# Linear-attention context phase: per-quadrant context matmuls, a double-buffered K/V tile with in-place ReLU, and one lagged context step per strip

A Trainium2 kernel in raw Bass, reviewed for correctness before it was run.

## The reference

~~~python
import numpy as np
import jax
import jax.numpy as jnp
def _softmax(x, axis=-1):
    return jax.nn.softmax(x, axis=axis)
def _gelu(x):
    return jax.nn.gelu(x, approximate=True)
def _silu(x):
    return jax.nn.silu(x)
def _sigmoid(x):
    return jax.nn.sigmoid(x)
def _layernorm(x, axis=-1, eps=1e-05):
    m = jnp.mean(x, axis=axis, keepdims=True)
    v = jnp.var(x, axis=axis, keepdims=True)
    return (x - m) / jnp.sqrt(v + eps)
def _scatter_add(tgt, idx, src, axis=0):
    return tgt.at[idx].add(src)
def _segment_sum(src, seg, n):
    return jax.ops.segment_sum(src, seg, n)
kernel_name = 'mk_conv_preact_d2_conv_nchw256_r2_c597e8'
def setup_inputs(seed: int=0):
    np.random.seed(seed)
    _w = jnp.asarray
    def _rec_inputs():
        import jax
        import jax.numpy as jnp
        _gk = jax.random.key(seed)
        x = -8.268e-05 + 0.9999 * jax.random.normal(jax.random.fold_in(_gk, 1), (4, 128, 112, 112), jnp.float32)
        return x
    x = _rec_inputs()
    def _L0_conv_setup():
        import jax, jax.numpy as jnp
        import numpy as np
        WIN = 8
        HEADS = 8
        LN_EPS = 1e-05
        key = jax.random.key(seed)
        ks = jax.random.split(key, 4)
        B, C, H, W = (4, 128, 112, 112)
        x = jax.random.normal(ks[0], (B, C, H, W), jnp.float32)
        ln_gamma = jnp.ones((C,), jnp.float32)
        ln_beta = jnp.zeros((C,), jnp.float32)
        s_in = float(np.sqrt(6.0 / (C + 3 * C)))
        w_qkv = jax.random.uniform(ks[1], (3 * C, C), jnp.float32, -s_in, s_in)
        b_qkv = jnp.zeros((3 * C,), jnp.float32)
        s_out = float(np.sqrt(6.0 / (C + C)))
        w_out = jax.random.uniform(ks[2], (C, C), jnp.float32, -s_out, s_out)
        b_out = jnp.zeros((C,), jnp.float32)
        return {'x': x, 'ln_gamma': ln_gamma, 'ln_beta': ln_beta, 'w_qkv': w_qkv, 'b_qkv': b_qkv, 'w_out': w_out, 'b_out': b_out}
    _L0_conv_all = _L0_conv_setup()
    _L0_conv_in = {k: v for k, v in _L0_conv_all.items() if k in ('ln_gamma', 'ln_beta', 'w_qkv', 'b_qkv', 'w_out', 'b_out')}
    del _L0_conv_all
    def _L1_conv_setup():
        import jax, jax.numpy as jnp
        import numpy as np
        B, C, H, W = (8, 128, 32, 32)
        NH = 8
        CM = 1024
        EPS = 1e-05
        def _repbn(x, g, b, m, v, alpha):
            bn = (x - m) * jax.lax.rsqrt(v + EPS) * g + b
            return bn + alpha * x
        key = jax.random.key(seed)
        ks = jax.random.split(key, 16)
        n = lambda k, s: jax.random.normal(k, s, dtype=jnp.float32) * 0.02
        return {'x': jax.random.normal(ks[0], (B, C, H, W), dtype=jnp.float32), 'Wqkv': n(ks[1], (C, 3 * C)), 'bqkv': n(ks[2], (3 * C,)), 'dw_w': n(ks[3], (C, 1, 3, 3)), 'dw_b': n(ks[4], (C,)), 'Wproj': n(ks[5], (C, C)), 'bproj': n(ks[6], (C,)), 'bn1_g': jnp.ones((C,), jnp.float32), 'bn1_b': jnp.zeros((C,), jnp.float32), 'bn1_m': n(ks[7], (C,)), 'bn1_v': jax.random.uniform(ks[8], (C,), dtype=jnp.float32) + 0.5, 'alpha1': jnp.ones((1,), jnp.float32), 'Wfc1': n(ks[9], (C, CM)), 'bfc1': n(ks[10], (CM,)), 'Wfc2': n(ks[11], (CM, C)), 'bfc2': n(ks[12], (C,)), 'bn2_g': jnp.ones((C,), jnp.float32), 'bn2_b': jnp.zeros((C,), jnp.float32), 'bn2_m': n(ks[13], (C,)), 'bn2_v': jax.random.uniform(ks[14], (C,), dtype=jnp.float32) + 0.5, 'alpha2': jnp.ones((1,), jnp.float32)}
    _L1_conv_all = _L1_conv_setup()
    _L1_conv_in = {k: v for k, v in _L1_conv_all.items() if k in ('Wqkv', 'bqkv', 'dw_w', 'dw_b', 'Wproj', 'bproj', 'bn1_g', 'bn1_b', 'bn1_m', 'bn1_v', 'alpha1', 'Wfc1', 'bfc1', 'Wfc2', 'bfc2', 'bn2_g', 'bn2_b', 'bn2_m', 'bn2_v', 'alpha2')}
    del _L1_conv_all
    return {'x': x, 'L0_conv_ln_gamma': _L0_conv_in['ln_gamma'], 'L0_conv_ln_beta': _L0_conv_in['ln_beta'], 'L0_conv_w_qkv': _L0_conv_in['w_qkv'], 'L0_conv_b_qkv': _L0_conv_in['b_qkv'], 'L0_conv_w_out': _L0_conv_in['w_out'], 'L0_conv_b_out': _L0_conv_in['b_out'], 'L1_conv_Wqkv': _L1_conv_in['Wqkv'], 'L1_conv_bqkv': _L1_conv_in['bqkv'], 'L1_conv_dw_w': _L1_conv_in['dw_w'], 'L1_conv_dw_b': _L1_conv_in['dw_b'], 'L1_conv_Wproj': _L1_conv_in['Wproj'], 'L1_conv_bproj': _L1_conv_in['bproj'], 'L1_conv_bn1_g': _L1_conv_in['bn1_g'], 'L1_conv_bn1_b': _L1_conv_in['bn1_b'], 'L1_conv_bn1_m': _L1_conv_in['bn1_m'], 'L1_conv_bn1_v': _L1_conv_in['bn1_v'], 'L1_conv_alpha1': _L1_conv_in['alpha1'], 'L1_conv_Wfc1': _L1_conv_in['Wfc1'], 'L1_conv_bfc1': _L1_conv_in['bfc1'], 'L1_conv_Wfc2': _L1_conv_in['Wfc2'], 'L1_conv_bfc2': _L1_conv_in['bfc2'], 'L1_conv_bn2_g': _L1_conv_in['bn2_g'], 'L1_conv_bn2_b': _L1_conv_in['bn2_b'], 'L1_conv_bn2_m': _L1_conv_in['bn2_m'], 'L1_conv_bn2_v': _L1_conv_in['bn2_v'], 'L1_conv_alpha2': _L1_conv_in['alpha2']}
def reference(x, L0_conv_ln_gamma, L0_conv_ln_beta, L0_conv_w_qkv, L0_conv_b_qkv, L0_conv_w_out, L0_conv_b_out, L1_conv_Wqkv, L1_conv_bqkv, L1_conv_dw_w, L1_conv_dw_b, L1_conv_Wproj, L1_conv_bproj, L1_conv_bn1_g, L1_conv_bn1_b, L1_conv_bn1_m, L1_conv_bn1_v, L1_conv_alpha1, L1_conv_Wfc1, L1_conv_bfc1, L1_conv_Wfc2, L1_conv_bfc2, L1_conv_bn2_g, L1_conv_bn2_b, L1_conv_bn2_m, L1_conv_bn2_v, L1_conv_alpha2):
    import jax
    import jax.numpy as jnp
    def _L0_conv_ref(x, ln_gamma, ln_beta, w_qkv, b_qkv, w_out, b_out):
        import jax, jax.numpy as jnp
        import numpy as np
        WIN = 8
        HEADS = 8
        LN_EPS = 1e-05
        B, C, H, W = x.shape
        w = WIN
        h = HEADS
        d = C // h
        T = w * w
        xb = jnp.transpose(x, (0, 2, 3, 1))
        win = xb.reshape(B, H // w, w, W // w, w, C)
        win = win.transpose(0, 1, 3, 2, 4, 5).reshape(-1, T, C)
        mu = jnp.mean(win, axis=-1, keepdims=True)
        var = jnp.var(win, axis=-1, keepdims=True)
        xn = (win - mu) * jax.lax.rsqrt(var + LN_EPS) * ln_gamma + ln_beta
        qkv = xn @ w_qkv.T + b_qkv
        q, k, v = jnp.split(qkv, 3, axis=-1)
        def to_heads(t):
            return t.reshape(t.shape[0], T, h, d).transpose(0, 2, 1, 3)
        q, k, v = (to_heads(q), to_heads(k), to_heads(v))
        scale = 1.0 / np.sqrt(d)
        scores = jnp.einsum('nhqd,nhkd->nhqk', q * scale, k)
        attn = jax.nn.softmax(scores, axis=-1)
        o = jnp.einsum('nhqk,nhkd->nhqd', attn, v)
        o = o.transpose(0, 2, 1, 3).reshape(-1, T, C)
        o = o @ w_out.T + b_out
        out = o.reshape(B, H // w, W // w, w, w, C)
        out = out.transpose(0, 1, 3, 2, 4, 5).reshape(B, H, W, C)
        return jnp.transpose(out, (0, 3, 1, 2))
    def _L1_conv_ref(x, Wqkv, bqkv, dw_w, dw_b, Wproj, bproj, bn1_g, bn1_b, bn1_m, bn1_v, alpha1, Wfc1, bfc1, Wfc2, bfc2, bn2_g, bn2_b, bn2_m, bn2_v, alpha2):
        import jax, jax.numpy as jnp
        import numpy as np
        B, C, H, W = (8, 128, 32, 32)
        NH = 8
        CM = 1024
        EPS = 1e-05
        def _repbn(x, g, b, m, v, alpha):
            bn = (x - m) * jax.lax.rsqrt(v + EPS) * g + b
            return bn + alpha * x
        b, c, h, w = x.shape
        n = h * w
        hd = c // NH
        scale = hd ** (-0.5)
        t = x.reshape(b, c, n).transpose(0, 2, 1)
        qkv = (t @ Wqkv + bqkv).reshape(b, n, 3, NH, hd).transpose(2, 0, 3, 1, 4)
        q, k, v = (qkv[0], qkv[1], qkv[2])
        q = jax.nn.relu(q) * scale
        k = jax.nn.relu(k)
        ctx = jnp.einsum('bhnd,bhne->bhde', k, v)
        out = jnp.einsum('bhnd,bhde->bhne', q, ctx)
        out = out.transpose(0, 2, 1, 3).reshape(b, n, c)
        img = out.transpose(0, 2, 1).reshape(b, c, h, w)
        img = jax.lax.conv_general_dilated(img, dw_w, (1, 1), 'SAME', feature_group_count=c)
        img = img + dw_b[None, :, None, None]
        out = img.reshape(b, c, n).transpose(0, 2, 1)
        out = out @ Wproj + bproj
        t = _repbn(t + out, bn1_g, bn1_b, bn1_m, bn1_v, alpha1)
        ff = jax.nn.gelu(t @ Wfc1 + bfc1, approximate=False) @ Wfc2 + bfc2
        t = _repbn(t + ff, bn2_g, bn2_b, bn2_m, bn2_v, alpha2)
        return t.transpose(0, 2, 1).reshape(b, c, h, w)
    def _gn(v, G=32, eps=1e-05):
        B_, C_, H_, W_ = v.shape
        g = v.reshape(B_, G, C_ // G, H_, W_)
        m = jnp.mean(g, axis=(2, 3, 4), keepdims=True)
        s = jnp.var(g, axis=(2, 3, 4), keepdims=True)
        return ((g - m) / jnp.sqrt(s + eps)).reshape(v.shape)
    def _ln_c(v, eps=1e-06):
        m = jnp.mean(v, axis=1, keepdims=True)
        s = jnp.var(v, axis=1, keepdims=True)
        return (v - m) / jnp.sqrt(s + eps)
    def _ln_t(v, eps=1e-05):
        m = jnp.mean(v, axis=-1, keepdims=True)
        s = jnp.var(v, axis=-1, keepdims=True)
        return (v - m) / jnp.sqrt(s + eps)
    def _to_tokens(v):
        B_, C_, H_, W_ = v.shape
        return v.reshape(B_, C_, H_ * W_).transpose(0, 2, 1)
    def _from_tokens(t, like):
        B_, C_, H_, W_ = like.shape
        return t.transpose(0, 2, 1).reshape(B_, C_, H_, W_)
    x = x + _L0_conv_ref(_gn(x), L0_conv_ln_gamma, L0_conv_ln_beta, L0_conv_w_qkv, L0_conv_b_qkv, L0_conv_w_out, L0_conv_b_out)
    x = x + _L1_conv_ref(_gn(x), L1_conv_Wqkv, L1_conv_bqkv, L1_conv_dw_w, L1_conv_dw_b, L1_conv_Wproj, L1_conv_bproj, L1_conv_bn1_g, L1_conv_bn1_b, L1_conv_bn1_m, L1_conv_bn1_v, L1_conv_alpha1, L1_conv_Wfc1, L1_conv_bfc1, L1_conv_Wfc2, L1_conv_bfc2, L1_conv_bn2_g, L1_conv_bn2_b, L1_conv_bn2_m, L1_conv_bn2_v, L1_conv_alpha2)
    return x
_drawn_inputs = setup_inputs
def setup_inputs(seed=0):
    import zlib
    import numpy as np
    out = dict(_drawn_inputs(seed))
    spreads = {'L0_conv_ln_gamma': (1.0, 0.6),
     'L0_conv_ln_beta': (0.0, 0.1),
     'L0_conv_b_qkv': (0.0, 0.1),
     'L0_conv_b_out': (0.0, 0.1),
     'L1_conv_bn1_g': (1.0, 0.2),
     'L1_conv_bn1_b': (0.0, 0.1),
     'L1_conv_bn2_g': (1.0, 0.2),
     'L1_conv_bn2_b': (0.0, 0.398)}
    factors = {'L1_conv_dw_b': 8.0,
     'L1_conv_bproj': 3.263,
     'L1_conv_bn1_m': 6.448,
     'L1_conv_bfc1': 8.0,
     'L1_conv_bfc2': 7.736,
     'L1_conv_bn2_m': 8.0}
    for name, (base, spread) in spreads.items():
        noise = np.random.default_rng([zlib.crc32(name.encode()), seed]).standard_normal(out[name].shape)
        drawn = base * np.exp(spread * noise) if base else spread * noise
        out[name] = jnp.asarray(drawn.astype(out[name].dtype))
    for name, factor in factors.items():
        out[name] = (out[name] * factor).astype(out[name].dtype)
    return out
~~~

## The kernel before

This version passed the check below.

Parts that the change does not touch are left out, as marked.

~~~python
from contextlib import ExitStack
import numpy as np
import concourse.bass as bass
from concourse import mybir
F32 = mybir.dt.float32
BF16 = mybir.dt.bfloat16
F32R = mybir.dt.float32r
ALU = mybir.AluOpType
ACT = mybir.ActivationFunctionType
AX = mybir.AxisListType
P = 128
NIMG, C, H, W = 4, 128, 112, 112
HW = H * W
WIN, NH, HD = 8, 8, 16
STRIP_ROWS = WIN
STRIPS = H // STRIP_ROWS
STRIP = STRIP_ROWS * W
GROUP_PAIRS = (4, 3)
GROUP_FIRST = (0, 4)
GROUPS = 2 * STRIPS
NG = NIMG * GROUPS
QUADS = 4
VCOLS = 2 * (HD + 1)
BLOCK_ROWS = 4
BLOCK = BLOCK_ROWS * W
BLOCKS = H // BLOCK_ROWS
NB = NIMG * BLOCKS
CM = 1024
NF = CM // P
QUADS_D = BLOCKS // 4
GN_STRIP = 12
GN_LEAD = 3
SPLIT_J = (0, 2, 3, 5)
NS = len(SPLIT_J)
WHOLE_J = tuple(j for j in range(NF) if j not in SPLIT_J)
FC1_BANKS = 4
FC2_LAG = 4
CTX_LAG = 2
QW = W + 2
RING = 4 * BLOCK_ROWS + 2
KV_CHUNKS = ((0, 2), (2, 2), (4, 2), (6, 1))
TAPS = [(dy, dx) for dy in range(3) for dx in range(3)]
NTAP = len(TAPS)
GN_EPS, LN_EPS, BN_EPS = 1e-5, 1e-5, 1e-5
VEC = ["gamma", "beta", "bq", "bk", "bout", "dwb", "bproj", "g1", "b1", "m1", "v1", "a1", "bfc2",
       "g2", "b2", "m2", "v2", "a2", "mask_lo", "mask_hi", "bv", "blq"]
NVEC = len(VEC)
WMATS = ["wq", "wk", "wv", "wout", "lwq", "lwk", "lwv", "wproj"]
CMATS = ["ident", "gmat", "cmask", "bias_lk", "bias_lv"]
def build(nc, x_d, vec_d, fc1b_d, dw_d, wm_d, cm_d, w1_d, w2_d, sel_d, out_d):
    with ExitStack() as ctx:
        def sb(name, shape, dt=F32, stack=ctx):
            return stack.enter_context(nc.sbuf_tensor(name, shape, dt))
        def sem(name):
            return ctx.enter_context(nc.semaphore(name))
        x1_d = nc.dram_tensor("x1", (NIMG, C, HW), F32, kind="Internal").ap()
        ximg = sb("ximg", [P, HW])
        vec = sb("vec", [P, NVEC])
        fc1b = sb("fc1b", [P, NF])
        dw = sb("dw", [P, 9])
        wm = sb("wm", [P, len(WMATS), P])
        cm = sb("cm", [P, len(CMATS), P])
        w1s = [sb(f"w1_{n}", [P, CM], F32R) for n in ("hi", "lo")]
        w2 = sb("w2", [P, NF, P])
# ... lines 65 to 74 left out
        gmv = sb("gmv", [P, 2, 2])
        gdev = sb("gdev", [P, 2])
        gvar = sb("gvar", [P, 2])
        gc = sb("gc", [P, 2, NIMG, 2])
        ctxm = sb("ctxm", [P, P])
        gpar = sb("gpar", [P, NIMG, 2])
        def v(name, n=1):
            k = VEC.index(name)
            return vec[:, k:k + n]
        def wmat(name):
            return wm[:, WMATS.index(name), :]
        def cmat(name):
            return cm[:, CMATS.index(name), :]
        PAR = ["bq_s", "bk_lo", "bk_hi", "s1", "B1", "cb", "s2", "B2", "r1", "r2", "K1", "K2"]
        def par_(name):
            k = PAR.index(name)
            return par[:, k:k + 1]
        stack_s = ExitStack()
        w1f = sb("w1f", [P, CM], F32, stack_s)
        sel_f = sb("sel_f", [P, 4 * P], F32, stack_s)
        stack_s.close()
        tfull = sb("tfull", [P, 2, STRIP])
        tsth = sb("tsth", [P, 2, STRIP], F32R)
        tstl = sb("tstl", [P, 2, STRIP], F32R)
        kv = sb("kv", [P, 4, 2, 2, P])
        krel = sb("krel", [P, 4, 2, P])
        stack_b = ExitStack()
        xs = sb("xs", [P, STRIP], F32, stack_b)
        sel16 = sb("sel16", [P, 4, P], BF16, stack_b)
        vx = sb("vx", [P, 2, 8, QUADS, VCOLS], F32, stack_b)
        qs = sb("qs", [P, 2, 8, 64], F32, stack_b)
        mx = sb("mx", [P, 2, P], BF16, stack_b)
        xg = sb("xg", [P, 2, 512], F32, stack_b)
        lnst = sb("lnst", [P, 2, 4, 6], F32, stack_b)
        lnmv = sb("lnmv", [P, 2, 4, 2], F32, stack_b)
        lnve = sb("lnve", [P, 2, 4], F32, stack_b)
        lnrs = sb("lnrs", [P, 2, 4], F32, stack_b)
        xc = sb("xc", [P, 2, 512], F32, stack_b)
        xn = sb("xn", [P, 2, 512], F32, stack_b)
        xns = [sb(f"xn_{n}", [P, 2, 512], F32R, stack_b) for n in ("hi", "lo")]
        kx = sb("kx", [P, 2, 8, 2, 64], F32, stack_b)
        q16 = sb("q16", [P, 2, 8, 64], BF16, stack_b)
        k16 = sb("k16", [P, 2, 8, 2, 64], BF16, stack_b)
        mt16 = sb("mt16", [P, 2, P], BF16, stack_b)
        prob = sb("prob", [P, QUADS, 8, 64], F32, stack_b)
        rden = sb("rden", [P, 2, 4, 8], F32, stack_b)
        oh = sb("oh", [P, 2, 512], F32, stack_b)
        ot = sb("ot", [P, 2, 512], F32, stack_b)
        ob = sb("ob", [P, 2, 512], F32, stack_b)
        stack_b.close()
# ... lines 125 to 144 left out
        bank = [ctx.enter_context(nc.psum_tensor(f"bank{n}", [P, 512], F32)) for n in range(8)]
# ... lines 146 to 242 left out
        NCONST = 5 + QUADS
# ... lines 244 to 250 left out
        def group_loop(eng, step, prologue, epilogue):
            prologue()
            def strip(i, s):
                for gg in range(2):
                    def near(k, g=(i * STRIPS + s) * 2 + gg if isinstance(s, int) else None):
                        return g is None or 0 <= g + k < NG
                    step((i * STRIPS + s) * 2 + gg, i, s, gg, near)
# ... lines 258 to 272 left out
        def block_loop(eng, step):
            def four(i, h):
                for u in range(4):
                    def near(k, b=i * BLOCKS + h * 4 + u if isinstance(h, int) else None):
                        return b is None or 0 <= b + k < NB
                    def at(k):
# ... lines 279 to 303 left out
        def _(sp):
            for dst, src in ((vec, vec_d), (fc1b, fc1b_d), (dw, dw_d), (wm, wm_d), (cm, cm_d)):
                sp.dma_start(dst[:], src).then_inc(consts_loaded, 16)
            for j in range(QUADS):
                sp.dma_start(sel_f[32 * j:32 * j + 32, :], sel_d[:, 0:4 * P]).then_inc(consts_loaded, 16)
# ... lines 309 to 317 left out
            def swap_strip(i, s):
                S = i * STRIPS + s
# ... lines 320 to 329 left out
                sp.dma_start(ximg[:, bass.ds(s * STRIP, STRIP)],
                             src[:, bass.ds(s * STRIP, STRIP)]).then_inc(xb_loaded, 16)
            load_xs(0, 0)
            for i in range(NIMG):
# ... lines 334 to 352 left out
            def load_next(i, h, sp_, base):
# ... lines 354 to 358 left out
                sp.dma_start(ximg[:, bass.ds(s * STRIP, STRIP)],
                             src[:, bass.ds(s * STRIP, STRIP)]).then_inc(xl_loaded[sp_], 16)
            def freed_c(i, h):
                for sp_ in range(2):
# ... lines 363 to 480 left out
        def _(act):
# ... lines 482 to 487 left out
            def late_high():
                act.wait_ge(late_loaded, 32)
                a.activation(w1s[0][:], w1f[:], ACT.Copy)
                for k, j in enumerate(SPLIT_J):
                    m = a.activation(w2s[0][:, k, :], w2[:, j, :], ACT.Copy)
                m.then_inc(late_hi, 1)
            def xn_evac(G, gg):
                n = P * GROUP_PAIRS[gg]
                act.wait_ge(xnt_mm, G + 1)
                a.activation(xn[:, gg, 0:n], bank[5][:, 0:n], ACT.Identity, bias=v("beta"),
                             scale=v("gamma"))
                a.activation(xns[0][:, gg, 0:n], bank[5][:, 0:n], ACT.Identity, bias=v("beta"),
                             scale=v("gamma")).then_inc(xn_ready, 1)
            def q_evac(G, gg):
                n = P * GROUP_PAIRS[gg]
                act.wait_ge(q_mm, G + 1)
                a.activation(qs[:, gg, 0:n // 64].rearrange("p w q -> p (w q)"), bank[6][:, 0:n], ACT.Identity,
                             bias=par_("bq_s"), scale=float(HD) ** -0.5).then_inc(q_ready, 1)
            def k_evac(G, gg):
                n = P * GROUP_PAIRS[gg]
                act.wait_ge(k_mm, G + 1)
                kp = bank[4][:, 0:n].rearrange("p (w k) -> p w k", k=64)
                a.activation(kx[:, gg, 0:n // 64, 0, :], kp, ACT.Identity, bias=par_("bk_lo"),
                             scale=v("mask_lo"))
                a.activation(kx[:, gg, 0:n // 64, 1, :], kp, ACT.Identity, bias=par_("bk_hi"),
                             scale=v("mask_hi")).then_inc(k_ready, 1)
            def v_evac(G, gg):
                act.wait_ge(v_mm, G + 1)
                for dst, src in value_blocks(gg):
                    m = a.activation(dst, src, ACT.Copy)
                m.then_inc(v_ready, 1)
            def exps(G, gg):
                n = P * GROUP_PAIRS[gg]
                act.wait_ge(st_mm, G + 1)
                for j in range(QUADS):
                    m = a.activation(prob[:, j, 0:n // 64].rearrange("p w q -> p (w q)"), bank[j][:, 0:n], ACT.Exp)
                m.then_inc(prob_ready, 1)
            def ot_evac(G, gg):
                n = P * GROUP_PAIRS[gg]
                act.wait_ge(ot_mm, G + 1)
                a.activation(ot[:, gg, 0:n], bank[6][:, 0:n], ACT.Identity, bias=v("bv")).then_inc(ot_ready, 1)
            def ob_evac(G, gg, reuse):
                n = P * GROUP_PAIRS[gg]
                act.wait_ge(out_mm, G + 1)
                if reuse:
                    act.wait_ge(x1_ready, G - 1)
                a.activation(ob[:, gg, 0:n], bank[4][:, 0:n], ACT.Identity, bias=v("bout"))\
                    .then_inc(ob_ready, 1)
            def prologue():
# ... lines 537 to 540 left out
                xn_evac(1, 1)
            def step(G, i, s, gg, near):
                ng = 1 - gg
                if near(1):
                    q_evac(G + 1, ng)
                    k_evac(G + 1, ng)
                if near(-1):
                    ot_evac(G - 1, ng)
                exps(G, gg)
                if gg == 1 and near(1):
                    v_evac(G + 1, ng)
                if near(-1):
                    ob_evac(G - 1, ng, near(-3))
                if near(2):
                    xn_evac(G + 2, gg)
                if i == 0 and at_norms(i, s) and gg == 0:
                    late_high()
            def epilogue():
                ot_evac(NG - 1, 1)
                ob_evac(NG - 1, 1, True)
            group_loop(act, step, prologue, epilogue)
            def high_strip(S, sp):
                act.wait_ge(tfull_ready, S + 1)
                a.activation(tsth[:, sp, :], tfull[:, sp, :], ACT.Copy).then_inc(tsth_ready, 1)
            def strip_c(S):
                for cc, (_, n) in enumerate(KV_CHUNKS):
                    K = S * len(KV_CHUNKS) + cc
                    act.wait_ge(kv_ready, K + 1)
                    a.activation(krel[:, cc, 0:n, :], kv[:, cc, 0:n, 0, :], ACT.Relu)\
                        .then_inc(krel_ready, 1)
            high_strip(0, 0)
            with act.Fori(0, NIMG * STRIPS // 2 - 1) as h:
                high_strip(h * 2 + 1, 1)
                strip_c(h * 2)
                high_strip(h * 2 + 2, 0)
                strip_c(h * 2 + 1)
            high_strip(NIMG * STRIPS - 1, 1)
            strip_c(NIMG * STRIPS - 2)
            strip_c(NIMG * STRIPS - 1)
            def tb_high(B, bb):
                act.wait_ge(tf_ready, B + 1)
                a.activation(tbh[:, bb, :], tf[:, bb, :], ACT.Copy).then_inc(tbh_ready, 1)
            def q_high(B, bb, prev=True, n=4):
                act.wait_ge(lq_mm, B + 1)
                if prev:
                    act.wait_ge(ql_ready, B)
                a.activation(qf[:], bank[n][:, 0:BLOCK], ACT.Relu, bias=v("blq"))
                a.activation(qh[:, bb, :], bank[n][:, 0:BLOCK], ACT.Relu, bias=v("blq"))\
                    .then_inc(qh_ready, 1)
            def o_read(B, u, prev=True, after=True, n=4):
                act.wait_ge(o_mm, B + 1)
                rows = bank[n][:, 0:BLOCK].rearrange("p (r c) -> p r c", c=W)
                for ring, row in ring_copies(u, prev, after):
                    a.activation(oring[:, ring, 1:W + 1], rows[:, row, :], ACT.Copy)
                a.activation(oring[:, ring_rows(u), 1:W + 1], rows, ACT.Copy).then_inc(o_ready, 1)
            def dw_high(B):
                act.wait_ge(tap_ready, (B + 1) * NTAP)
                a.activation(dwh[:], bank[5][:, 0:BLOCK], ACT.Copy).then_inc(dwh_ready, 1)
            def scaled_x(i, b, bb):
                a.activation(ub[:, bb, :], ximg[:, bass.ds(b * BLOCK, BLOCK)], ACT.Identity,
                             bias=gpar[:, i, 1:2], scale=gpar[:, i, 0:1]).then_inc(u_ready, 1)
            def t1_high(B, bb):
                act.wait_ge(t1_ready, B + 1)
                a.activation(t1h[:, bb, :], t1[:, bb, :], ACT.Copy).then_inc(t1h_ready, 1)
                a.activation(wb[:, bb, :], t1[:, bb, :], ACT.Identity, bias=par_("K2"),
                             scale=par_("s2")).then_inc(wb_ready, 1)
            def hidden(B, j):
                H = B * NF + j
                act.wait_ge(h_mm, H + 1)
                if j not in SPLIT_J:
                    a.activation(hw[:, WHOLE_J.index(j), :], bank[j % FC1_BANKS][:, 0:BLOCK], ACT.Gelu,
                                 bias=fc1b[:, j:j + 1]).then_inc(hf_ready, 1)
                    return
                k = SPLIT_J.index(j)
                if k >= 2:
                    act.wait_ge(hl_ready, B * NS + k - 1)
                a.activation(hf[:, k % 2, :], bank[j % FC1_BANKS][:, 0:BLOCK], ACT.Gelu,
                             bias=fc1b[:, j:j + 1]).then_inc(hf_ready, 1)
                act.wait_ge(hf_ready, H + 1)
                a.activation(hh[:, k, :], hf[:, k % 2, :], ACT.Copy).then_inc(hh_ready, 1)
            def step_d(Q, B, u, near, at):
# ... lines 622 to 632 left out
                if near(4):
                    b = at(4)[1]
                    o_read(B + 4, u, prev=not (isinstance(b, int) and b == 0),
                           after=not (isinstance(b, int) and b == BLOCKS - 1))
            act.wait_ge(gpar_ready, 1)
            act.wait_ge(oring_clear, 1)
            tb_high(0, 0)
            tb_high(1, 1)
            q_high(0, 0, prev=False, n=0)
            tb_high(2, 0)
            q_high(1, 1, n=1)
            for k in range(2, 4):
                o_read(k - 2, k - 2, prev=False, n=4 + k)
                tb_high(k + 1, (k + 1) % 2)
                q_high(k, k % 2, n=k)
# ... lines 648 to 654 left out
        def _(dve):
            d = nc.vector
            dve.wait_ge(consts_loaded, 16 * NCONST)
            d.tensor_copy(ident16[:], cmat("ident"))
            dve.wait_ge(ones_set, 3)
            d.tensor_copy(sel16[:].rearrange("p a b -> p (a b)"), sel_f[:]).then_inc(consts_cast, 1)
            d.tensor_scalar(par_("bq_s"), v("bq"), float(HD) ** -0.5, None, ALU.mult)
            d.tensor_tensor(par_("bk_lo"), v("bk"), v("mask_lo"), ALU.mult)
            d.tensor_tensor(par_("bk_hi"), v("bk"), v("mask_hi"), ALU.mult)
            d.tensor_scalar(par_("s1"), v("v1"), BN_EPS, None, ALU.add).then_inc(par_sq, 1)
            d.tensor_scalar(par_("s2"), v("v2"), BN_EPS, None, ALU.add).then_inc(par_sq, 1)
# ... lines 666 to 670 left out
            d.tensor_tensor(par_("r1"), par_("r1"), v("g1"), ALU.mult)
            d.tensor_tensor(par_("r2"), par_("r2"), v("g2"), ALU.mult).then_inc(par_chain, 1)
            dve.wait_ge(par_chain, 3)
            d.tensor_tensor(par_("B1"), v("m1"), par_("r1"), ALU.mult)
# ... lines 675 to 707 left out
            def norm_spread(n, kinds):
# ... lines 709 to 714 left out
                dve.wait_ge(gdev1, n * 2 + 2)
                d.tensor_tensor(gdev[:, k0:k1], gdev[:, k0:k1], gdev[:, k0:k1], ALU.mult).then_inc(gdev_ready, 1)
            def norm_variance(n, kinds):
                k0, k1 = kinds[0][0], kinds[-1][0] + 1
# ... lines 719 to 721 left out
            def gn_apply(G, image, s, gg):
# ... lines 723 to 725 left out
                d.tensor_scalar(by_window(xg[:, gg, :], gg), windows(s, gg), gc[:, 0, image, 0:1],
                                gc[:, 0, image, 1:2], ALU.mult, ALU.add).then_inc(xg_ready, 1)
            def ln_stats(G, gg):
                n = GROUP_PAIRS[gg]
# ... lines 730 to 766 left out
            def normalise(G, gg, h):
                k = min(2, GROUP_PAIRS[gg] - 2 * h)
                dve.wait_ge(pv_mm, G * 2 + 1 + h)
                src = bank[6 + h][:, 0:k * QUADS * VCOLS].rearrange("p (t e c) -> p t e c", e=8, c=HD + 1)
                d.reciprocal(rden[:, gg, 2 * h:2 * h + k, :], src[:, :, :, HD]).then_inc(rden_ready, 1)
                dve.wait_ge(rden_ready, G * 2 + 1 + h)
                r = rden[:, gg, 2 * h:2 * h + k, :].unsqueeze(3).to_broadcast([P, k, 8, HD])
                dst = oh[:, gg, 2 * P * h:2 * P * h + P * k].rearrange("p (t e c) -> p t e c", e=8, c=HD)
                d.tensor_tensor(dst, src[:, :, :, 0:HD], r, ALU.mult).then_inc(oh_ready[h], 1)
            def bn_halves(dst, src):
                for h in range(2):
                    m = d.bn_stats(dst(h), src[:, h * BLOCK:(h + 1) * BLOCK])
# ... lines 779 to 800 left out
            def step(G, i, s, gg, near):
# ... lines 802 to 811 left out
                if norms:
                    norm_variance(i + 1, norms_at(i))
                if i + 1 < NIMG and isinstance(s, int) and s == 0:
                    next_stats(i, gg)
                if near(2):
# ... lines 817 to 829 left out
                if gg == 0:
                    v_evac(G + 1, ng)
                    if i + 1 < NIMG and not (isinstance(s, int) and (s == 0 or s >= GN_STRIP)):
                        next_stats(i, s + 2)
                else:
                    if near(-2):
                        strip_stats(*strip_back(i, s), G - 1)
                    if i + 1 < NIMG and isinstance(s, int) and s == 0:
                        next_stats(i, 2)
                    if i == 0 and isinstance(s, int) and s == STRIPS - 1:
                        late_low()
            def epilogue():
                normalise(NG - 1, 1, 0)
                normalise(NG - 1, 1, 1)
            for s in range(STRIPS):
                dve.wait_ge(x0_loaded[s % 2], 16 * (s // 2 + 1))
                m = bn_halves(lambda h: gst1[:, s * 2 + h, :], ximg[:, s * STRIP:(s + 1) * STRIP])
            m.then_inc(gst_ready, 1)
            dve.wait_ge(par_ready, 1)
            hold(dve)
            norm_moments(((0, 0),))
            norm_spread(0, ((0, 0),))
            norm_variance(0, ((0, 0),))
            dve.wait_ge(gcoef_ready, 1)
            group_loop(dve, step, prologue, epilogue)
            def norm_strip(i, h, sp):
                s = h * 2 + sp
                if i == 0:
                    dve.wait_ge(xb_loaded, ((NIMG - 1) * STRIPS + s + 1) * 16)
                else:
                    dve.wait_ge(xl_loaded[sp], ((i - 1) * (STRIPS // 2) + h + 1) * 16)
                hold(dve)
                if not (i == 0 and isinstance(h, int) and h == 0):
                    dve.wait_ge(tstl_ready, i * STRIPS + s - 1)
                d.tensor_scalar(tfull[:, sp, :], ximg[:, bass.ds(s * STRIP, STRIP)], gc[:, 1, i, 0:1],
                                gc[:, 1, i, 1:2], ALU.mult, ALU.add).then_inc(tfull_ready, 1)
            def strip_c(S):
                for cc, (_, n) in enumerate(KV_CHUNKS):
                    dve.wait_ge(kv_mm, S * len(KV_CHUNKS) + cc + 1)
                    src = bank[2 + cc][:, 0:2 * P * n].rearrange("p (t c) -> p t c", c=2 * P)
                    bias = cm[:, CMATS.index("bias_lk"):CMATS.index("bias_lk") + 2, :]\
                        .rearrange("p (a b) c -> p a (b c)", a=1).to_broadcast([P, n, 2 * P])
                    d.tensor_tensor(kv[:, cc, 0:n].rearrange("p t b c -> p t (b c)"), src, bias,
                                    ALU.add).then_inc(kv_ready, 1)
            def context_masked(i):
                dve.wait_ge(ctx_mm, (i + 1) * (STRIPS * len(KV_CHUNKS)))
                if i > 0:
                    dve.wait_ge(ctxm_ready, i * 3)
                d.tensor_tensor(ctxm[:], bank[6 + i % 2][:, 0:P], cmat("cmask"), ALU.mult).then_inc(ctxm_ready, 1)
                dve.wait_ge(ctxm_ready, i * 3 + 1)
                d.tensor_copy(ctxs[0][:, i, :], ctxm[:]).then_inc(ctxm_ready, 1)
                dve.wait_ge(ctxm_ready, i * 3 + 2)
                d.tensor_tensor(ctxs[1][:, i, :], ctxm[:], ctxs[0][:, i, :].bitcast(F32), ALU.subtract)\
                    .then_inc(ctxm_ready, 1)
            dve.wait_ge(gcoef_ready, NIMG + 1)
            norm_strip(0, 0, 0)
            norm_strip(0, 0, 1)
            for i in range(NIMG):
                def pair(h):
                    for sp in range(2):
                        strip_c(i * STRIPS + h * 2 + sp)
                        if i == 0 and isinstance(h, int) and h == 0 and sp == 0:
                            strip_stats(NIMG - 1, STRIPS - 1, NG)
                        if not (isinstance(h, int) and h == STRIPS // 2 - 1):
                            norm_strip(i, h + 1, sp)
                        elif i + 1 < NIMG:
                            if i + 1 == NIMG - 1 and sp == 0:
                                dve.wait_ge(gcoef_ready, NIMG + 2)
                            norm_strip(i + 1, 0, sp)
                pair(0)
                with dve.Fori(1, STRIPS // 2 - 1) as h:
                    pair(h)
                pair(STRIPS // 2 - 1)
                if i == 0:
                    norm_moments(((1, NIMG - 1),))
                    norm_spread(NIMG + 1, ((1, NIMG - 1),))
                    norm_variance(NIMG + 1, ((1, NIMG - 1),))
                else:
                    context_masked(i - 1)
            def norm_block(Q, u, image, b, bb):
                if u % 2 == 0:
                    dve.wait_ge(xl_loaded[u % 4 // 2], ((NIMG - 1) * QUADS_D + Q + u // 4 + 1) * 16)
                    hold(dve)
                d.tensor_scalar(tf[:, bb, :], ximg[:, bass.ds(b * BLOCK, BLOCK)], gc[:, 1, image, 0:1],
                                gc[:, 1, image, 1:2], ALU.mult, ALU.add).then_inc(tf_ready, 1)
            def tb_low(B, bb):
                dve.wait_ge(tbh_ready, B + 1)
                d.tensor_tensor(tbl[:, bb, :], tf[:, bb, :], tbh[:, bb, :].bitcast(F32), ALU.subtract)\
                    .then_inc(tbl_ready, 1)
            def q_low(B, bb):
                dve.wait_ge(qh_ready, B + 1)
                d.tensor_tensor(ql[:, bb, :], qf[:], qh[:, bb, :].bitcast(F32), ALU.subtract)\
                    .then_inc(ql_ready, 1)
            def taps(B, u, k0, k1, image, last=False, first=False):
                acc = bank[5][:, 0:BLOCK].rearrange("p (r c) -> p r c", c=W)
                for k in range(k0, k1):
                    dy, dx = TAPS[k]
                    if k == 0:
                        if not first:
                            dve.wait_ge(dwl_ready, B)
                        dve.wait_ge(o_ready, B + 1 if last else B + 2)
                        if last:
                            dve.wait_ge(pad_ready, image + 1)
                    else:
                        dve.wait_ge(tap_ready, B * NTAP + k)
                    src = oring[:, BLOCK_ROWS * u + dy:BLOCK_ROWS * (u + 1) + dy, dx:dx + W]
                    if k == 0:
                        m = d.tensor_scalar(acc, src, dw[:, k:k + 1], None, ALU.mult)
                    else:
                        m = d.scalar_tensor_tensor(acc, src, dw[:, k:k + 1], acc, ALU.mult, ALU.add)
                    m.then_inc(tap_ready, 1)
            def dw_low(B):
# ... lines 942 to 944 left out
            def mix(B, bb):
                dve.wait_ge(u_ready, B + 1)
                dve.wait_ge(proj_mm, B + 1)
                d.scalar_tensor_tensor(t1[:, bb, :], bank[4][:, 0:BLOCK], par_("s1"), ub[:, bb, :],
                                       ALU.mult, ALU.add).then_inc(t1_ready, 1)
            def t1_low(B, bb):
                dve.wait_ge(t1h_ready, B + 1)
                d.tensor_tensor(t1l[:, bb, :], t1[:, bb, :], t1h[:, bb, :].bitcast(F32),
                                ALU.subtract).then_inc(t1l_ready, 1)
            def finish(B, S, bb, reuse):
# ... lines 955 to 958 left out
                d.scalar_tensor_tensor(yb[:, bb, :], bank[6 + bb][:, 0:BLOCK], par_("s2"), xw[:, bb, :],
                                       ALU.mult, ALU.add).then_inc(y_ready, 1)
            def step_d(Q, B, u, near, at):
                if near(-1):
# ... lines 963 to 967 left out
                def taps_ahead(k0, k1):
                    if near(2):
                        image, b = at(2)
                        taps(B + 2, (u + 2) % 4, k0, k1, image, isinstance(b, int) and b == BLOCKS - 1)
                taps_ahead(0, 3)
                if near(4):
# ... lines 974 to 1009 left out
        def _(pe):
# ... lines 1011 to 1013 left out
            pe.wait_ge(consts_cast, 1)
            mm(bank[7][:, 0:1], wmat("wproj"), v("dwb"), start=True, stop=True).then_inc(cb_mm, 1)
            pe.wait_ge(weights_lo, 1)
            def group_means(n, kinds):
                k0, k1 = kinds[0][0], kinds[-1][0] + 1
                pe.wait_ge(gmv_ready, n + 1)
                mm(bank[7][:, 440 + 2 * k0:440 + 2 * k1], cmat("gmat"), mv[:, k0:k1, :].rearrange("p k c -> p (k c)"),
                   start=True, stop=True).then_inc(gmean_mm, 1)
            def group_variances(n, kinds):
                k0, k1 = kinds[0][0], kinds[-1][0] + 1
# ... lines 1024 to 1031 left out
            def ln_back(G, gg):
# ... lines 1033 to 1035 left out
                m.then_inc(xnt_mm, 1)
            def split_mm(out, w, x, start=True, stop=True):
                mm(out, w[0], x[0], start=start, stop=False)
                mm(out, w[1], x[0], start=False, stop=False)
# ... lines 1040 to 1081 left out
            def attend(G, gg, h):
                for t in range(2 * h, min(2 * h + 2, GROUP_PAIRS[gg])):
                    for j in range(QUADS):
                        for w2 in range(2):
                            c = (t % 2) * QUADS * VCOLS + j * VCOLS
                            m = mm(bank[6 + h][64 * w2:64 * w2 + 64, c:c + VCOLS],
                                   prob[:, j, 2 * t + w2, :], vx[:, gg, 2 * t + w2, j, :], start=True, stop=True)
                m.then_inc(pv_mm, 1)
            def out_transpose(G, gg):
                pe.wait_ge(oh_ready[0], G + 1)
                pe.wait_ge(oh_ready[1], G + 1)
                for t in range(GROUP_PAIRS[gg]):
                    m = tr(bank[6][:, P * t:P * t + P], oh[:, gg, P * t:P * t + P], cmat("ident"))
                m.then_inc(ot_mm, 1)
            def out_project(G, gg):
                n = P * GROUP_PAIRS[gg]
                pe.wait_ge(ot_ready, G + 1)
                mm(bank[4][:, 0:n], wmat("wout"), ot[:, gg, 0:n], start=True, stop=True).then_inc(out_mm, 1)
            def prologue():
                ln_transpose(0, 0)
# ... lines 1102 to 1147 left out
                    ln_back(G + 2, gg)
            def epilogue():
                G = NG - 1
                pe.wait_ge(prob_ready, G + 1)
                pe.wait_ge(v_ready, G + 1)
                attend(G, 1, 0)
                attend(G, 1, 1)
                out_transpose(G, 1)
                pe.wait_ge(ob_ready, G)
                out_project(G, 1)
            group_means(0, ((0, 0),))
            group_variances(0, ((0, 0),))
            group_loop(pe, step, prologue, epilogue)
            NK = len(KV_CHUNKS)
            def lkv(S, sp, cc):
                t0, n = KV_CHUNKS[cc]
                for t in range(n):
                    c = slice(P * (t0 + t), P * (t0 + t) + P)
                    for k, (x, w) in enumerate(((tsth, lws[0]), (tsth, lws[1]), (tstl, lws[0]))):
                        if cc == 0 and t == 0 and k == 2:
                            pe.wait_ge(tstl_ready, S + 1)
                        m = mm(bank[2 + cc][:, 2 * P * t:2 * P * t + 2 * P], x[:, sp, c],
                               w[:, 1:3, :].rearrange("p a b -> p (a b)"), start=(k == 0), stop=(k == 2))
                m.then_inc(kv_mm, 1)
            def context(i, K, cc, first=False, last=False):
                n = KV_CHUNKS[cc][1]
                pe.wait_ge(krel_ready, K + 1)
                for t in range(n):
                    m = mm(bank[6 + i % 2][:, 0:P], krel[:, cc, t, :], kv[:, cc, t, 1, :],
                           start=(first and t == 0), stop=(last and t == n - 1), skip_group_check=True)
                m.then_inc(ctx_mm, 1)
            def strip_c(i, s, sp):
                S = i * STRIPS + s
                start = isinstance(s, int) and s == 0
                pe.wait_ge(tsth_ready, S + 1)
                for cc in range(NK):
                    lkv(S, sp, cc)
                    lagged, c = S * NK + cc - CTX_LAG, (cc - CTX_LAG) % NK
                    if not start:
                        context(i, lagged, c)
                    elif cc >= CTX_LAG:
                        if cc == CTX_LAG and i > 1:
                            pe.wait_ge(ctxm_ready, i * 3 - 3)
                        context(i, lagged, c, first=(cc == CTX_LAG))
                    elif i > 0:
                        context(i - 1, lagged, c, last=(cc == CTX_LAG - 1))
            pe.wait_ge(ob_ready, NG)
            for i in range(NIMG):
                strip_c(i, 0, 0)
                strip_c(i, 1, 1)
                with pe.Fori(1, STRIPS // 2) as h:
                    for sp in range(2):
                        strip_c(i, h * 2 + sp, sp)
                if i == 0:
                    group_means(NIMG + 1, ((1, NIMG - 1),))
                    group_variances(NIMG + 1, ((1, NIMG - 1),))
                    pe.wait_ge(gvar_ready, NIMG + 2)
            for cc in range(NK - CTX_LAG, NK):
                context(NIMG - 1, NIMG * STRIPS * NK - NK + cc, cc, last=(cc == NK - 1))
            def lq(B, bb, n=4):
                pe.wait_ge(tbh_ready, B + 1)
                pe.wait_ge(tbl_ready, B + 1)
                split_mm(bank[n][:, 0:BLOCK], [w[:, 0, :] for w in lws],
                         [tbh[:, bb, :], tbl[:, bb, :]]).then_inc(lq_mm, 1)
            def attention_out(B, image, bb, n=4):
                pe.wait_ge(ql_ready, B + 1)
                split_mm(bank[n][:, 0:BLOCK], [c[:, image, :] for c in ctxs], [qh[:, bb, :], ql[:, bb, :]])\
                    .then_inc(o_mm, 1)
            def project(B):
                pe.wait_ge(dwl_ready, B + 1)
                split_mm(bank[4][:, 0:BLOCK], [w[:, 3, :] for w in lws], [dwh[:], dwl[:]])\
                    .then_inc(proj_mm, 1)
            def fc1(B, bb, j):
                if j >= FC1_BANKS:
                    pe.wait_ge(hf_ready, B * NF + j - FC1_BANKS + 1)
                out = bank[j % FC1_BANKS][:, 0:BLOCK]
                if j == 0:
                    pe.wait_ge(t1l_ready, B + 1)
                split_mm(out, [x[:, P * j:P * j + P] for x in w1s], [t1h[:, bb, :], t1l[:, bb, :]])\
                    .then_inc(h_mm, 1)
            def fc2(B, bb, j):
                out = bank[6 + bb][:, 0:BLOCK]
                first, last = j == 0, j == NF - 1
                if j in SPLIT_J:
                    k = SPLIT_J.index(j)
                    pe.wait_ge(hl_ready, B * NS + k + 1)
                    m = split_mm(out, [w[:, k, :] for w in w2s], [hh[:, k, :], hl[:, k, :]],
                                 start=first, stop=last)
                else:
                    pe.wait_ge(hf_ready, B * NF + j + 1)
                    m = mm(out, w2[:, j, :], hw[:, WHOLE_J.index(j), :], start=first, stop=last)
                if last:
                    m.then_inc(ff_mm, 1)
            def step_d(Q, B, u, near, at):
# ... lines 1242 to 1260 left out
            lq(1, 1, n=1)
            pe.wait_ge(ctxm_ready, NIMG * 3)
            for k in range(4):
                if k >= 2:
# ... lines 1265 to 1270 left out
_HEAD_ORDER = np.concatenate([np.arange(HD) + HD * (j + 4 * s) for j in range(QUADS) for s in range(2)])
def _constants():
# ... lines 1273 to 1275 left out
    head = np.arange(P) // HD
    cmask = (head[:, None] == head[None, :]).astype(np.float32) * np.float32(HD ** -0.5)
    sel = np.zeros((32, 16, P), np.float32)
    for r in range(32):
        sel[r, r // 2, 64 * (r % 2):64 * (r % 2) + 64] = -1.0
    mask_lo = ((np.arange(P) // HD) % 2 == 0).astype(np.float32)
    return eye, gmat, cmask, sel, mask_lo, np.float32(1) - mask_lo
def kernel(**inputs):
    import concourse.bacc as _bacc
    from concourse.bass_utils import run_bass_kernel_spmd as _run
    a = {k: np.asarray(t) for k, t in inputs.items()}
    eye, gmat, cmask, sel, mask_lo, mask_hi = _constants()
    o = _HEAD_ORDER
    wqkv, bqkv = a["L0_conv_w_qkv"], a["L0_conv_b_qkv"]
# ... lines 1290 to 1323 left out
    args = [nc.dram_tensor(k, t.shape, mybir.dt.from_np(t.dtype), kind="ExternalInput").ap()
            for k, t in arrays.items()]
    args.append(nc.dram_tensor("y_out", (NIMG, C, HW), F32, kind="ExternalOutput").ap())
# ... lines 1327 to 1330 left out
~~~

## The change

The context of the second attention is only needed on its head-diagonal blocks, so the 128x128 product per token tile becomes four 32x32 products, each landing in its own PSUM quadrant and sharing columns 0 to 31 of the bank. The mask step broadcasts those 32 columns four times against `cmask` to rebuild the block-diagonal matrix. To issue all of a strip's context matmuls together, `kv` gets two buffers selected by strip parity, and the ReLU on K is done in place so that `krel` disappears. The context of strip S-1 runs in the middle of strip S, with `ctx_mm` now counting strips.

~~~diff
--- before.py
+++ after.py
@@ -35,8 +35,9 @@
 WHOLE_J = tuple(j for j in range(NF) if j not in SPLIT_J)
 FC1_BANKS = 4
 FC2_LAG = 4
 CTX_LAG = 2
+QUAD = P // QUADS
 QW = W + 2
 RING = 4 * BLOCK_ROWS + 2
 KV_CHUNKS = ((0, 2), (2, 2), (4, 2), (6, 1))
 TAPS = [(dy, dx) for dy in range(3) for dx in range(3)]
@@ -95,10 +96,9 @@
         stack_s.close()
         tfull = sb("tfull", [P, 2, STRIP])
         tsth = sb("tsth", [P, 2, STRIP], F32R)
         tstl = sb("tstl", [P, 2, STRIP], F32R)
-        kv = sb("kv", [P, 4, 2, 2, P])
-        krel = sb("krel", [P, 4, 2, P])
+        kv = sb("kv", [P, 2, 4, 2, 2, P])
         stack_b = ExitStack()
         xs = sb("xs", [P, STRIP], F32, stack_b)
         sel16 = sb("sel16", [P, 4, P], BF16, stack_b)
         vx = sb("vx", [P, 2, 8, QUADS, VCOLS], F32, stack_b)
@@ -561,23 +561,23 @@
             group_loop(act, step, prologue, epilogue)
             def high_strip(S, sp):
                 act.wait_ge(tfull_ready, S + 1)
                 a.activation(tsth[:, sp, :], tfull[:, sp, :], ACT.Copy).then_inc(tsth_ready, 1)
-            def strip_c(S):
+            def strip_c(S, sp):
                 for cc, (_, n) in enumerate(KV_CHUNKS):
                     K = S * len(KV_CHUNKS) + cc
                     act.wait_ge(kv_ready, K + 1)
-                    a.activation(krel[:, cc, 0:n, :], kv[:, cc, 0:n, 0, :], ACT.Relu)\
+                    a.activation(kv[:, sp, cc, 0:n, 0, :], kv[:, sp, cc, 0:n, 0, :], ACT.Relu)\
                         .then_inc(krel_ready, 1)
             high_strip(0, 0)
             with act.Fori(0, NIMG * STRIPS // 2 - 1) as h:
                 high_strip(h * 2 + 1, 1)
-                strip_c(h * 2)
+                strip_c(h * 2, 0)
                 high_strip(h * 2 + 2, 0)
-                strip_c(h * 2 + 1)
+                strip_c(h * 2 + 1, 1)
             high_strip(NIMG * STRIPS - 1, 1)
-            strip_c(NIMG * STRIPS - 2)
-            strip_c(NIMG * STRIPS - 1)
+            strip_c(NIMG * STRIPS - 2, 0)
+            strip_c(NIMG * STRIPS - 1, 1)
             def tb_high(B, bb):
                 act.wait_ge(tf_ready, B + 1)
                 a.activation(tbh[:, bb, :], tf[:, bb, :], ACT.Copy).then_inc(tbh_ready, 1)
             def q_high(B, bb, prev=True, n=4):
@@ -862,21 +862,23 @@
                 if not (i == 0 and isinstance(h, int) and h == 0):
                     dve.wait_ge(tstl_ready, i * STRIPS + s - 1)
                 d.tensor_scalar(tfull[:, sp, :], ximg[:, bass.ds(s * STRIP, STRIP)], gc[:, 1, i, 0:1],
                                 gc[:, 1, i, 1:2], ALU.mult, ALU.add).then_inc(tfull_ready, 1)
-            def strip_c(S):
+            def strip_c(S, sp):
                 for cc, (_, n) in enumerate(KV_CHUNKS):
                     dve.wait_ge(kv_mm, S * len(KV_CHUNKS) + cc + 1)
                     src = bank[2 + cc][:, 0:2 * P * n].rearrange("p (t c) -> p t c", c=2 * P)
                     bias = cm[:, CMATS.index("bias_lk"):CMATS.index("bias_lk") + 2, :]\
                         .rearrange("p (a b) c -> p a (b c)", a=1).to_broadcast([P, n, 2 * P])
-                    d.tensor_tensor(kv[:, cc, 0:n].rearrange("p t b c -> p t (b c)"), src, bias,
+                    d.tensor_tensor(kv[:, sp, cc, 0:n].rearrange("p t b c -> p t (b c)"), src, bias,
                                     ALU.add).then_inc(kv_ready, 1)
             def context_masked(i):
-                dve.wait_ge(ctx_mm, (i + 1) * (STRIPS * len(KV_CHUNKS)))
+                dve.wait_ge(ctx_mm, (i + 1) * STRIPS)
                 if i > 0:
                     dve.wait_ge(ctxm_ready, i * 3)
-                d.tensor_tensor(ctxm[:], bank[6 + i % 2][:, 0:P], cmat("cmask"), ALU.mult).then_inc(ctxm_ready, 1)
+                quads = bank[6 + i % 2][:, 0:QUAD].rearrange("p (j c) -> p j c", j=1).to_broadcast([P, QUADS, QUAD])
+                d.tensor_tensor(ctxm[:].rearrange("p (j c) -> p j c", j=QUADS), quads,
+                                cmat("cmask").rearrange("p (j c) -> p j c", j=QUADS), ALU.mult).then_inc(ctxm_ready, 1)
                 dve.wait_ge(ctxm_ready, i * 3 + 1)
                 d.tensor_copy(ctxs[0][:, i, :], ctxm[:]).then_inc(ctxm_ready, 1)
                 dve.wait_ge(ctxm_ready, i * 3 + 2)
                 d.tensor_tensor(ctxs[1][:, i, :], ctxm[:], ctxs[0][:, i, :].bitcast(F32), ALU.subtract)\
@@ -886,9 +888,9 @@
             norm_strip(0, 0, 1)
             for i in range(NIMG):
                 def pair(h):
                     for sp in range(2):
-                        strip_c(i * STRIPS + h * 2 + sp)
+                        strip_c(i * STRIPS + h * 2 + sp, sp)
                         if i == 0 and isinstance(h, int) and h == 0 and sp == 0:
                             strip_stats(NIMG - 1, STRIPS - 1, NG)
                         if not (isinstance(h, int) and h == STRIPS // 2 - 1):
                             norm_strip(i, h + 1, sp)
@@ -1168,30 +1170,31 @@
                             pe.wait_ge(tstl_ready, S + 1)
                         m = mm(bank[2 + cc][:, 2 * P * t:2 * P * t + 2 * P], x[:, sp, c],
                                w[:, 1:3, :].rearrange("p a b -> p (a b)"), start=(k == 0), stop=(k == 2))
                 m.then_inc(kv_mm, 1)
-            def context(i, K, cc, first=False, last=False):
-                n = KV_CHUNKS[cc][1]
-                pe.wait_ge(krel_ready, K + 1)
-                for t in range(n):
-                    m = mm(bank[6 + i % 2][:, 0:P], krel[:, cc, t, :], kv[:, cc, t, 1, :],
-                           start=(first and t == 0), stop=(last and t == n - 1), skip_group_check=True)
+            def contexts(i, S, sp, first=False, last=False):
+                pe.wait_ge(krel_ready, S * NK + NK)
+                for cc, (_, n) in enumerate(KV_CHUNKS):
+                    for t in range(n):
+                        for j in range(QUADS):
+                            c = slice(QUAD * j, QUAD * j + QUAD)
+                            m = mm(bank[6 + i % 2][c, 0:QUAD], kv[:, sp, cc, t, 0, c], kv[:, sp, cc, t, 1, c],
+                                   start=(first and cc == 0 and t == 0), stop=(last and cc == NK - 1 and t == n - 1),
+                                   skip_group_check=True)
                 m.then_inc(ctx_mm, 1)
             def strip_c(i, s, sp):
                 S = i * STRIPS + s
                 start = isinstance(s, int) and s == 0
                 pe.wait_ge(tsth_ready, S + 1)
                 for cc in range(NK):
                     lkv(S, sp, cc)
-                    lagged, c = S * NK + cc - CTX_LAG, (cc - CTX_LAG) % NK
-                    if not start:
-                        context(i, lagged, c)
-                    elif cc >= CTX_LAG:
-                        if cc == CTX_LAG and i > 1:
-                            pe.wait_ge(ctxm_ready, i * 3 - 3)
-                        context(i, lagged, c, first=(cc == CTX_LAG))
-                    elif i > 0:
-                        context(i - 1, lagged, c, last=(cc == CTX_LAG - 1))
+                    if cc == CTX_LAG - 1:
+                        if not start:
+                            if isinstance(s, int) and s == 1 and i > 1:
+                                pe.wait_ge(ctxm_ready, i * 3 - 3)
+                            contexts(i, S - 1, 1 - sp, first=(isinstance(s, int) and s == 1))
+                        elif i > 0:
+                            contexts(i - 1, S - 1, 1 - sp, last=True)
             pe.wait_ge(ob_ready, NG)
             for i in range(NIMG):
                 strip_c(i, 0, 0)
                 strip_c(i, 1, 1)
@@ -1201,10 +1204,9 @@
                 if i == 0:
                     group_means(NIMG + 1, ((1, NIMG - 1),))
                     group_variances(NIMG + 1, ((1, NIMG - 1),))
                     pe.wait_ge(gvar_ready, NIMG + 2)
-            for cc in range(NK - CTX_LAG, NK):
-                context(NIMG - 1, NIMG * STRIPS * NK - NK + cc, cc, last=(cc == NK - 1))
+            contexts(NIMG - 1, NIMG * STRIPS - 1, 1, last=True)
             def lq(B, bb, n=4):
                 pe.wait_ge(tbh_ready, B + 1)
                 pe.wait_ge(tbl_ready, B + 1)
                 split_mm(bank[n][:, 0:BLOCK], [w[:, 0, :] for w in lws],
~~~

## The check

The check is the build for the chip, then a run in the instruction-level simulator with its race detector on. The run must end, and the outputs must be finite and agree with the reference within bounds. The ways it can end:

A. it passes
B. a data race: two accesses to the same memory (SBUF, PSUM or DRAM) that nothing orders, a PSUM bank conflict among them
C. a semaphore race: a wait that different increments can meet, or an increment or clear that is not ordered with a wait and can change what the wait sees
D. deadlock or hang: instructions wait on each other for ever, whether the build finds the cycle, the simulator stops, or the run times out
E. NaN or inf turns up in an output or on the way
F. wrong values: finite, but they differ from the reference by more than the check allows
G. a read of memory that was never written or still holds another tile's data, or an access out of bounds
H. the build refuses the kernel: no space, an operand or instruction that the hardware rules do not allow, or a check of the builder such as low-precision accumulation
I. the chip stops the program with an error

## The review, before the run

**Context values.** Quadrant j receives K columns 32j..32j+31 against the same V columns, on PSUM partitions 32j..32j+31. The broadcast `quads` times `cmask` is nonzero only where the heads match, which forces j = p // 32. The result equals the old masked product.

**PSUM flags.** `start` is set on the first matmul of each of the four quadrants. The Trainium skill's PSUM page says such a clear covers the bank only in the quadrants written, so the four groups do not disturb each other.

**Banks 6 and 7.** Image i's first context waits `ctxm_ready, i * 3 - 3` when i > 1, so bank 6 + i % 2 has been read by then. The `group_means` use of bank 7 ends at `pe.wait_ge(gvar_ready, NIMG + 2)`, before image 1 starts there. Safe.

**Counts.** `ctx_mm` rises once per strip. Image 0 gives 13 inside its own strips and one in `strip_c(1, 0, 0)`, which matches `(i + 1) * STRIPS`. The final call brings it to 56. STRIPS is even, so S parity equals `sp` on all three engines, and `1 - sp` names the buffer of S-1.

**`kv` reuse.** DVE writes `kv[:, sp]` for S+2 after `kv_mm` of S+2. PE issues those matmuls after `contexts(S)`, which waited for all of S's ReLUs. The DVE write, in-place ACT pass, PE read and next DVE write are ordered.

**`tsth` reuse.** `high_strip(S+2)` follows ACT's `strip_c(S)`, whose `kv_ready` waits imply that `lkv(S)` finished. Safe.

**Space.** `kv` plus `krel` took 12288 bytes per partition; the new `kv` takes 16384. The later tensors move up by 4 KiB. A rough sum stays a little below 208 KiB, though some declarations are not shown.

**Banks 2 to 5, the least trusted place.** `lkv(S+1, cc)` overwrites `bank[2 + cc]`, which DVE's `strip_c(S)` reads into `kv`. PE never waits on `kv_ready`. Within an image, the only thing that told PE about this read was the `krel_ready` wait inside the context step.

- Before: just ahead of `lkv(S+1, 0)` PE ran the context for K = 4S+1 and waited for `krel_ready` >= 4S+2. ACT reaches that only after DVE has evacuated chunks 0 and 1 of S. Each later chunk stayed covered the same way.
- After: `contexts(S)` runs in strip S+1 at `cc == CTX_LAG - 1`, that is after `lkv(S+1, 0)` and `lkv(S+1, 1)`. The last earlier wait is in `contexts(S-1)`, for `krel_ready` >= 4S. That covers strip S-1 only.

With S = 0 there is no context call at all in the first strip. PE runs `lkv(0, 0..3)` and then `lkv(1, 0)` into bank 2.

Within an image, the remaining waits do not help. `tsth_ready` >= 2 comes from `high_strip(1, 1)`, which ACT issues before `strip_c(0, 0)`, from a `tfull` that DVE wrote before its own `strip_c(0)`. In the steady state `norm_strip` for S+1 likewise precedes DVE's `strip_c(S)`. `tstl_ready` is tested only at k == 2, after two matmuls have already been issued into bank 2, and it descends from the same early `tsth`.

So, within an image, DVE's `tensor_tensor` read of bank 2 for (S, 0) and PE's start matmul of (S+1, 0) are unordered. Bank 3 with chunk 1 is the same. Banks 4 and 5 are protected by `contexts(S)`. The pair is also a same-bank access by two engines, which the PSUM page says the chip does not arbitrate. Favourable timing would not create an ordering for the detector.

**Deadlock.** The waits in `contexts` depend only on earlier PE matmuls, and DVE and ACT drain them without needing later PE work.

Chances: A 4%, B 87%, C 1%, D 1%, E 0.5%, F 2%, G 0.5%, H 3.5%, I 0.5%.

Forecast: B

## The result

The version failed with a data race.

~~~text
PsumBankConflict: PSUM bank conflict (core 0): DVE READ(bank2) and the earlier PE WRITE(bank2) both use PSUM bank 2, partitions 0-31, and nothing orders them: the earlier instruction is PE instruction #13474 and engine DVE is only synchronized with PE instructions through #13457. Two engines may not access one 2048-byte PSUM bank within the same 32-partition quadrant at the same time, reads included and whether or not their bytes overlap (here partitions 0-127 on PE and 0-127 on DVE): the bank is one single-ported RAM per partition and the hardware does not arbitrate. On trn2 the NEFF runs to completion and NRT reports TRAINIUM_NC_ERROR_TYPE_PSUM_COLLISION (NRT_EXEC_COMPLETED_WITH_ERR, code 1004), a colliding read can return corrupted data and a colliding Activation or DVE write is mostly dropped; measured for every pairing of a PE write, an Activation read or write and a DVE read or write in one block, clean across quadrants and across banks. Order the two with a semaphore wait, or put them on different banks. (neuron-cc's scheduler fences such pairs, in a pass concourse does not run; Tile serializes the accesses to each PSUM bank.)
Prior Instruction I-16542 :  PE Matmult out=[dt.float32@bank2_set:[[512, 128], [1, 256]]] in=[dt.float32r@lw_lo_set+128:[[512, 128], [1, 256]], dt.float32r@tsth_set+896:[[1792, 128], [1, 128]]] start_tensor_calc=False stop_tensor_calc=False tile_size=(128, 128) tile_position=(0, 0) 
Current Instruction I-8556 : DVE TensorTensor wait:S[kv_mm]>=1 out=[dt.float32@kv_set:[[4096, 128], [1, 512]]] in=[dt.float32@bank2_set:[[512, 128], [1, 512]], dt.float32@cm_set+384:[[640, 128], [0, 2], [1, 256]]] op=AluOpType.add  update:S[kv_ready]++1
~~~

## The repair

A later version passed the same check. Against the failing version:

~~~diff
--- before.py
+++ after.py
@@ -1180,18 +1180,20 @@
                             m = mm(bank[6 + i % 2][c, 0:QUAD], kv[:, sp, cc, t, 0, c], kv[:, sp, cc, t, 1, c],
                                    start=(first and cc == 0 and t == 0), stop=(last and cc == NK - 1 and t == n - 1),
                                    skip_group_check=True)
                 m.then_inc(ctx_mm, 1)
             def strip_c(i, s, sp):
                 S = i * STRIPS + s
                 start = isinstance(s, int) and s == 0
                 pe.wait_ge(tsth_ready, S + 1)
                 for cc in range(NK):
+                    if not (start and i == 0):
+                        pe.wait_ge(kv_ready, S * NK + cc - NK + 1)
                     lkv(S, sp, cc)
                     if cc == CTX_LAG - 1:
                         if not start:
                             if isinstance(s, int) and s == 1 and i > 1:
                                 pe.wait_ge(ctxm_ready, i * 3 - 3)
                             contexts(i, S - 1, 1 - sp, first=(isinstance(s, int) and s == 1))
                         elif i > 0:
                             contexts(i - 1, S - 1, 1 - sp, last=True)
             pe.wait_ge(ob_ready, NG)
~~~

## Why

**The two instructions.** The DVE instruction waits `kv_mm>=1` and writes the start of `kv`. That is `strip_c(0, 0)` at chunk 0, reading `bank[2]` with strip 0's K and V products.

The PE instruction writes columns 0 to 255 of bank 2, so t = 0. It takes `tsth` at offset 896, which is buffer 1, and multiplies by `lw_lo`. In `lkv` that is the pair `(tsth, lws[1])`, k = 1. Buffer 1 means an odd strip.

**The trip, counted.** Each token tile takes three matmuls, so strip 0's chunks take 6, 6, 6 and 3. `kv_mm` first rises on the last matmul of chunk 0. After it come 15 matmuls of chunks 1 to 3, then k = 0 and k = 1 of strip 1, chunk 0. That is 17 steps. The message gives #13474 for the PE write and #13457 as the last PE instruction DVE is synchronized with, and their difference is 17. The pair is therefore `lkv(1, 1, 0)` overwriting bank 2 against DVE's evacuation of `(0, 0)`. The count leaves the waits out, and the match is exact.

**Why nothing orders them.** PE never waited on DVE's bank read directly. The order came through the context step. In the old code, strip 0 at cc = 3 ran `context(i, lagged, c, first=(cc == CTX_LAG))` with K = 1, so PE waited for `krel_ready` >= 2. ACT reaches that only after DVE has signalled `kv_ready` 2, which means chunks 0 and 1 are out of banks 2 and 3. Each later `lkv` was covered by the context call before it.

The change moved all of a strip's context work to `if cc == CTX_LAG - 1:` of the next strip. In strip 0 of image 0 no context call is left. In strip 1, `contexts` first runs after `lkv(1, 1, 0)` and `lkv(1, 1, 1)`. Within an image PE enters `lkv(S, sp, 0)` knowing `krel_ready` >= 4(S-1), which covers strips up to S-2.

The remaining wait before that `lkv`, `pe.wait_ge(tsth_ready, S + 1)`, does not help. DVE's `norm_strip` and ACT's `high_strip` for strip S both precede their own `strip_c` of strip S-1. Banks 4 and 5 stayed covered because `contexts` runs before their `lkv`.

**The repair.** It adds one guarded wait before `lkv`: `pe.wait_ge(kv_ready, S * NK + cc - NK + 1)`. This equals (S-1)·4 + cc + 1, exactly the count after DVE has finished reading chunk cc of strip S-1. The guard `if not (start and i == 0)` skips the first strip, which has no predecessor.

It is a cure. The reuse of the bank now waits on completion of the read it would destroy. For cc of 2 and 3 the wait is already implied by `contexts`; for cc of 0 and 1 it is what was missing. Nothing else changed, and the four-quadrant matmuls, the broadcast mask, the in-place ReLU and the two-buffer `kv` all passed with it in place. They are not part of the fault.

**Not settled.** One report is printed, so the bank 3 case is read from the code and not shown by a message. It also assumes that the `tstl_ready` wait, which comes before `lkv(1, 1, 1)` and whose producer is not printed, does not imply DVE's read of bank 3. The tool calls the PE write the earlier one but gives no times, so how far the two overlapped is not shown.

## On a chip

Yes, it could do harm. The Trainium skill's PSUM page says a PE write and a VectorE access to the same bank and quadrant at once are not arbitrated: the run ends with status 1004 and a colliding read mostly returns wrong data, and if PE got ahead without overlapping, the code would let DVE read strip 1's partial products as strip 0's. How often the two would meet on a chip was not run.

## The review in hindsight

The review was right, and the step that decided it was asking what told PE that DVE had finished with `bank[2 + cc]`. It answered "PE never waits on `kv_ready`", worked out the old threshold (`krel_ready` >= 4S+2 ahead of `lkv(S+1, 0)`) and the new one (`krel_ready` >= 4S, strip S-1 only), and named banks 2 and 3 as exposed and 4 and 5 as covered.

It also closed the alternative orderings through `tsth_ready` and noted that `tstl_ready` is tested only at k == 2. The reported PE write is the k = 1 matmul, just before that wait.

One small flaw: that `tstl_ready` "descends from the same early `tsth`" was stated without the producer of `tstl` being printed. The conclusion for bank 2 did not need it, because two unordered matmuls precede that wait; the claim about bank 3 did, because its matmuls come after that wait.

## What to carry to other kernels

When a change moves or batches a consumer step, list every wait inside it and ask which other buffers those waits were protecting. Here a wait for the ReLU result was also what kept PE from refilling a PSUM bank DVE was still reading. For each bank that is written again, compute the semaphore value the writer has seen at that point and compare it with the count at which the last reader finishes, for the first trip and for the steady state. A direct wait on the reader's own semaphore, as in the repair, does not depend on where another step is placed.
